# A change to a kernel

A Trainium2 kernel in raw Bass. Each change is traced through the code before it is run; then its result is given, and at the end why.

## The inputs

From the reference program:

~~~python
kernel_name = 'mk_perceiver_d2_seqx_r2_ea95c6'
~~~

The reference program's inputs, by name, type and shape:

~~~text
x: float32 [1, 512, 512]
ctx_1024: float32 [1, 8192, 512]
L0_xattn_W_q: float32 [512, 512]
L0_xattn_W_k: float32 [512, 512]
L0_xattn_W_v: float32 [512, 512]
L0_xattn_W_o: float32 [512, 512]
L0_attn_W_in: float32 [512, 512]
L0_attn_b_in: float32 [512]
L0_attn_W_out: float32 [512, 512]
L0_attn_b_out: float32 [512]
L0_attn_Wc: float32 [8, 64, 4]
L0_attn_A: float32 [8, 4, 21]
L0_attn_V: float32 [8, 4, 64]
L0_attn_base: float32 [8, 21, 64]
L0_attn_alphas: float32 [8]
L0_ffn_w1: float32 [2048, 512]
L0_ffn_conv_w: float32 [2048, 1, 3]
L0_ffn_conv_b: float32 [2048]
L0_ffn_w2: float32 [512, 2048]
L1_xattn_Wq: float32 [512, 512]
L1_xattn_bq: float32 [512]
L1_xattn_Wk: float32 [512, 512]
L1_xattn_bk: float32 [512]
L1_xattn_Wv: float32 [512, 512]
L1_xattn_bv: float32 [512]
L1_xattn_Wo: float32 [512, 512]
L1_xattn_bo: float32 [512]
L1_attn_w_q: float32 [512, 512]
L1_attn_s_q: float32 []
L1_attn_b_q: float32 [512]
L1_attn_w_k: float32 [512, 512]
L1_attn_s_k: float32 []
L1_attn_b_k: float32 [512]
L1_attn_w_v: float32 [512, 512]
L1_attn_s_v: float32 []
L1_attn_b_v: float32 [512]
L1_attn_w_o: float32 [512, 512]
L1_attn_s_o: float32 []
L1_attn_b_o: float32 [512]
L1_ffn_w_gate: int32 [1536, 512]
L1_ffn_w_up: int32 [1536, 512]
L1_ffn_w_down: int32 [512, 1536]
~~~

## The kernel

This version passes the check below. Parts that the changes do not touch are left out, as marked.

~~~python
import numpy as np
import concourse.bass as bass
import concourse.mybir as mybir
from concourse.alu_op_type import AluOpType as ALU
F32 = mybir.dt.float32
F32R = mybir.dt.float32r
BF16 = mybir.dt.bfloat16
ACT = mybir.ActivationFunctionType
AX = mybir.AxisListType
P = 128
TOK = 512
D = 512
KT = D // P
HEADS = 16
DH = D // HEADS
HPG = P // DH
CTX = 8192
CHUNK = 512
CHUNKS = CTX // CHUNK
GL = HEADS // HPG // 2
SCALE = float(1.0 / np.sqrt(np.float32(DH)))
EPS = 1e-5
FAR = 1e30
KROWS = 3 * DH + 2
def f32(ap):
    return ap.bitcast(F32)
# ... lines 27 to 55 left out
class Scope:
# ... lines 57 to 61 left out
    def sb(self, name, shape, dtype):
        return self.stack.enter_context(self.nc.sbuf_tensor(f"{self.tag}_{name}", shape, dtype))
    def psum(self, name, shape):
        return self.stack.enter_context(self.nc.psum_tensor(f"{self.tag}_{name}", shape, F32))
    def sem(self, name):
        self.sems.append(self.nc.alloc_semaphore(name=f"{self.tag}_{name}"))
        return self.sems[-1]
# ... lines 69 to 72 left out
def after(eng, done):
    for sem, count in done:
        eng.wait_ge(sem, count)
def normalise(nc, dve, act_done, s, x, normed, stats, n_done):
# ... lines 77 to 81 left out
        dve.bn_aggr(mv[:, t, :], st[:, t, :]).then_inc(n_done, 1)
    dve.wait_ge(n_done, 2 * KT)
    dve.tensor_scalar(root[:, 0, :], mv[:, :, 1], EPS, None, ALU.add).then_inc(n_done, 1)
    dve.wait_ge(act_done, 1)
    dve.reciprocal(root[:, 2, :], root[:, 1, :]).then_inc(n_done, 1)
    dve.wait_ge(n_done, 2 * KT + 2)
    for t in range(KT):
        dve.tensor_scalar(normed[:, t, :], x[:, t, :], mv[:, t, 0:1], root[:, 2, t:t + 1],
                          ALU.subtract, ALU.mult).then_inc(n_done, 1)
NORM_EPS = 2 * KT + 1
NORM_ALL = 3 * KT + 2
LAST = 15
HALF_TILES = KT // 2
# ... lines 95 to 100 stand in the diff
    before = [(c - 1, g, t) for g in (2, 3) for t in range(KT)] if c > 0 else []
    own = [(c, g, t) for g in (0, 1) for t in range(KT)] if c < CHUNKS else []
    return before, own
def quad_number(c, g, t):
    return QUADS * c + KT * g + t
class Queries:
    def __init__(self, nc, s):
        self.qs = s.sb("qs", [P, HEADS // HPG, HPG, TOK], F32R)
        self.mxc = s.sb("mxc", [P, KT, HEADS, CHUNKS], F32)
        self.keys = nc.dram_tensor("ctx_keys", (2, HEADS // HPG, P, CTX), F32).ap()
        self.values = nc.dram_tensor("ctx_values", (HEADS // HPG, CHUNKS, P, KT * P), F32).ap()
        self.bank = s.stack.enter_context(nc.psum_tensor(f"{s.tag}_bank", [P, 8, 512], F32))
def context_maxima(nc, I, keep, block):
    from contextlib import ExitStack
    ident, ident_made, Q = keep["ident"], keep["ident_made"], keep["queries"]
    qs, mxc, bank = Q.qs, Q.mxc, Q.bank
    with ExitStack() as stack:
        s = Scope(nc, stack, "cm", keep["stages"])
        wk = [s.sb(f"wk{i}", [P, KT, D], F32R) for i in range(2)]
        wv = [s.sb(f"wv{i}", [P, KT, D], F32R) for i in range(2)]
        q_hi = s.sb("q_hi", [P, KT, TOK], F32R)
        ctx_raw = s.sb("ctx_raw", [P, 2, HALF_TILES, CHUNK], F32)
# ... lines 123 to 129 stand in the diff
        ctx_in, cut_hi, cut_lo = [s.sem(f"ctx_in{i}") for i in range(2)], s.sem("cut_hi"), s.sem("cut_lo")
        normed_n, rooted, turned = s.sem("normed_n"), s.sem("rooted"), s.sem("turned")
        wq_hi, wq_lo, wk_hi, wk_lo, wv_hi, wv_lo = (s.sem(f"w{n}_{p}") for n in "qkv" for p in ("hi", "lo"))
        xt_hi, xt_lo, q_full, q_hi_n, q_lo_n, stacked = (s.sem("xt_hi"), s.sem("xt_lo"), s.sem("q_full"), s.sem("q_hi_n"),
# ... lines 134 to 140 stand in the diff
            p = Scope(nc, early, "prep", keep["stages"])
            x = p.sb("x", [P, KT, D], F32)
            raw = [p.sb(f"raw{i}", [P, KT, D], F32) for i in range(2)]
            wq = [p.sb(f"wq{i}", [P, KT, D], F32R) for i in range(2)]
            stats = p.sb("st", [P, KT, 6], F32), p.sb("mv", [P, KT, 2], F32), p.sb("root", [P, 3, KT], F32)
            xt = [p.sb(f"xt{i}", [P, KT, TOK], F32R) for i in range(2)]
            q_lo = p.sb("q_lo", [P, KT, TOK], F32R)
            @block.sync
            def _(sp):
                sp.dma_start(x[:], rows(I["x"])).then_inc(x_in, 16)
                sp.dma_start(raw[0][:], rows(I["L0_xattn_W_q"])).then_inc(wq_in, 16)
                sp.dma_start(raw[1][:], rows(I["L0_xattn_W_k"])).then_inc(wk_in, 16)
                for piece in range(2):
                    sp.dma_start(ctx_raw[:, piece], rows(I["ctxT"])[:, HALF_TILES * piece:HALF_TILES * (piece + 1), 0:CHUNK]).then_inc(ctx_in[piece], 16)
# ... lines 155 to 157 left out
                for j in range(HPG):
                    for b, part in enumerate((q_hi, q_hi, q_lo)):
                        sp.dma_start(f32(qs[DH * b:DH * b + DH, :, j, :]), f32(part[DH * j:DH * j + DH, :, :])).then_inc(stacked, 16)
            @block.scalar
            def _(act):
# ... lines 163 to 165 left out
                for k in range(KT):
                    nc.scalar.copy(wq[0][:, k, :], raw[0][:, k, :]).then_inc(wq_hi, 1)
                for k in range(KT):
                    act.wait_ge(turned, k + 1)
                    nc.scalar.copy(xt[0][:, k, :], bank[:, 4 + k, :]).then_inc(xt_hi, 1)
                act.wait_ge(wk_in, 16)
                for k in range(KT):
                    nc.scalar.copy(wk[0][:, k, :], raw[1][:, k, :]).then_inc(wk_hi, 1)
                for k in range(KT):
                    act.wait_ge(ctx_in[k // HALF_TILES], 16)
                    nc.scalar.copy(ctx[0][0][:, k, :], ctx_raw[:, k // HALF_TILES, k % HALF_TILES, :]).then_inc(cut_hi, 1)
                    act.wait_ge(q_full, k + 1)
                    nc.scalar.copy(q_hi[:, k, :], bank[:, k, :]).then_inc(q_hi_n, 1)
                act.wait_ge(wv_in, 16)
                for k in range(KT):
                    nc.scalar.copy(wv[0][:, k, :], raw[0][:, k, :]).then_inc(wv_hi, 1)
            @block.gpsimd
            def _(pool):
                for k in range(KT):
                    pool.wait_ge(wk_hi, k + 1)
                    nc.gpsimd.tensor_tensor(wk[1][:, k, :], raw[1][:, k, :], f32(wk[0][:, k, :]), ALU.subtract).then_inc(wk_lo, 1)
                for k in range(KT):
                    pool.wait_ge(cut_hi, k + 1)
                    nc.gpsimd.tensor_tensor(ctx[0][1][:, k, :], ctx_raw[:, k // HALF_TILES, k % HALF_TILES, :], f32(ctx[0][0][:, k, :]),
                                            ALU.subtract).then_inc(cut_lo, 1)
                for k in range(KT):
                    pool.wait_ge(wv_hi, k + 1)
                    nc.gpsimd.tensor_tensor(wv[1][:, k, :], raw[0][:, k, :], f32(wv[0][:, k, :]), ALU.subtract).then_inc(wv_lo, 1)
            @block.vector
            def _(dve):
                dve.wait_ge(x_in, 16)
                normalise(nc, nc.vector, rooted, p, x, x, stats, normed_n)
                for k in range(KT):
                    dve.wait_ge(wq_hi, k + 1)
                    nc.vector.tensor_tensor(wq[1][:, k, :], raw[0][:, k, :], f32(wq[0][:, k, :]), ALU.subtract).then_inc(wq_lo, 1)
                for k in range(KT):
                    dve.wait_ge(xt_hi, k + 1)
                    nc.vector.tensor_tensor(xt[1][:, k, :], bank[:, 4 + k, :], f32(xt[0][:, k, :]), ALU.subtract).then_inc(xt_lo, 1)
                for k in range(KT):
                    dve.wait_ge(q_hi_n, k + 1)
                    nc.vector.tensor_tensor(q_lo[:, k, :], bank[:, k, :], f32(q_hi[:, k, :]), ALU.subtract).then_inc(q_lo_n, 1)
            @block.tensor
            def _(pe):
                pe.wait_ge(ident_made, 2)
                pe.wait_ge(normed_n, NORM_ALL)
                for k in range(KT):
                    for t in range(KT):
                        ins = nc.tensor.transpose(bank[:, 4 + k, P * t:P * t + P], x[:, t, P * k:P * k + P], ident[:])
                    ins.then_inc(turned, 1)
                pe.wait_ge(wq_lo, KT)
                pe.wait_ge(xt_lo, KT)
                for m in range(KT):
                    cols = slice(P * m, P * m + P)
# ... lines 219 to 224 stand in the diff
            after(sp, prepared)
            for c in range(CHUNKS):
                if c + 1 < CHUNKS:
                    for piece in range(2):
                        sp.wait_ge(cut_lo, KT * c + HALF_TILES * (piece + 1))
                        sp.dma_start(ctx_raw[:, piece], rows(I["ctxT"])[:, HALF_TILES * piece:HALF_TILES * (piece + 1),
                                                                       CHUNK * (c + 1):CHUNK * (c + 2)]).then_inc(ctx_in[piece], 16)
# ... lines 232 to 280 stand in the diff
                    for quad in before[2 * m:2 * m + 2]:
                        maxima(*quad)
                    if c < CHUNKS:
                        if c == 1 and m == 0:
                            after(dve, prepared)
# ... lines 286 to 307 stand in the diff
            pe.wait_ge(q_lo_n, KT)
            for c in range(CHUNKS + 1):
                before, own = maxima_of(c)
                b = ctx[c % 2]
                for m in range(KT):
                    if c < CHUNKS:
                        if m == 0:
                            pe.wait_ge(cut_lo, KT * (c + 1))
                        if m >= 2:
                            pe.wait_ge(k_lo_n, KT * c + m - 1)
                        elif c >= 1:
                            pe.wait_ge(v_n, KT * (c - 1) + m + 3)
                        cols = slice(P * m, P * m + P)
                        for half in range(2):
                            k0 = HALF_TILES * half
                            ins = split_product(nc.tensor, bank[:, 6 + m % 2, :], lambda k: wk[0][:, k0 + k, cols], lambda k: wk[1][:, k0 + k, cols],
                                                lambda k: b[0][:, k0 + k, :], lambda k: b[1][:, k0 + k, :],
                                                steps=HALF_TILES, start=half == 0, stop=half == 1)
                            if half == 1:
                                ins.then_inc(k_full, 1)
                            for quad in before[2 * m + half:2 * m + half + 1]:
                                maxima(*quad)
                    else:
                        for quad in before[2 * m:2 * m + 2]:
                            maxima(*quad)
                if c == CHUNKS:
                    continue
                if c == 0:
                    pe.wait_ge(wv_lo, KT)
                for t in range(KT):
                    if t < 2:
                        pe.wait_ge(k_lo_n, KT * c + t + 3)
                    else:
                        pe.wait_ge(v_n, KT * c + t - 1)
                    keys = slice(P * t, P * t + P)
                    for half in range(2):
                        k0 = HALF_TILES * half
                        ins = split_product(nc.tensor, bank[:, 6 + t % 2, :], lambda k: b[0][:, k0 + k, keys], lambda k: b[1][:, k0 + k, keys],
                                            lambda k: wv[0][:, k0 + k, :], lambda k: wv[1][:, k0 + k, :],
                                            steps=HALF_TILES, start=half == 0, stop=half == 1)
                        if half == 1:
                            ins.then_inc(v_full, 1)
                        maxima(*own[2 * t + half])
def context_mixing(nc, I, keep, block):
# ... lines 352 to 358 stand in the diff
        ks = [s.sb(f"ks{i}", [P, HPG, CHUNK], F32R) for i in range(NKV)]
        v = [s.sb(f"v{i}", [P, KT, P], F32) for i in range(NKV)]
        probs = [s.sb(f"probs{i}", [P, HPG, KT, TOK], F32) for i in range(NPROBS)]
        psums = [s.sb(f"psums{i}", [P, HPG, TOK], F32) for i in range(2)]
        mx = s.sb("mx", [P, KT, P], F32)
        neg_max = s.sb("neg_max", [P, TOK], F32)
        nm = s.sb("nm", [P, 2, TOK], F32R)
        ones_at = s.sb("ones_at", [P, G, DH], F32)
        pv, sums = 6, 7
        k_in, v_in = [s.sem(f"k_in{i}") for i in range(NKV)], [s.sem(f"v_in{i}") for i in range(NKV)]
        ones_in, set_up = s.sem("ones_in"), s.sem("set_up")
        maxed, maxima_full, chained, rows_in = s.sem("maxed"), s.sem("maxima_full"), s.sem("chained"), s.sem("rows_in")
# ... lines 371 to 374 left out
        def _(sp):
            after(sp, done)
            def load(n):
                g, c = n // CHUNKS, n % CHUNKS
                cols = slice(CHUNK * c, CHUNK * (c + 1))
# ... lines 380 to 383 left out
                for b, part in enumerate((0, 1, 0)):
                    sp.dma_start(f32(ks[n % NKV][DH * b:DH * b + DH, :, :]),
                                 Q.keys[part, g].rearrange("(j d) c -> d j c", j=HPG)[:, :, cols]).then_inc(k_in[n % NKV], 16)
                if n >= NKV:
                    sp.wait_ge(pv_full, 2 * (n - NKV + 1))
                sp.dma_start(v[n % NKV][:], Q.values[g, c].rearrange("p (t d) -> p t d", t=KT)).then_inc(v_in[n % NKV], 16)
            load(0)
            sp.wait_ge(chained, 3)
            for g in range(G):
                for part in range(2):
                    r = 3 * DH + part
                    sp.dma_start(f32(qs[r:r + 1, g, :, :]), f32(nm[g:P:DH, part, :])).then_inc(rows_in, 16)
# ... lines 396 to 398 left out
        def _(pool):
# ... lines 400 to 404 left out
            for n in range(UNITS):
# ... lines 406 to 409 left out
                nc.gpsimd.tensor_tensor(out, p[:, j, 0, :], p[:, j, 1, :], ALU.add).then_inc(pool_summed, 1)
                pool.wait_ge(ring_read, 8 * n + HPG + j + 1)
                for k in (2, 3):
                    pool.wait_ge(pool_summed, 3 * n + k - 1)
                    nc.gpsimd.tensor_tensor(out, out, p[:, j, k, :], ALU.add).then_inc(pool_summed, 1)
        @block.scalar
        def _(act):
            after(act, done)
            for n in range(UNITS):
                for pair in range(2):
                    for j in range(HPG):
# ... lines 421 to 427 left out
                        nc.scalar.activation(probs[n % NPROBS][:, j, 2 * pair:2 * pair + 2, :], bank[:, b:b + 2, :], ACT.Exp,
                                             scale=SCALE).then_inc(ring_read, 1)
        @block.vector
        def _(dve):
# ... lines 432 to 440 left out
            for t in range(KT):
                nc.vector.tensor_reduce(mx[:, t, :].rearrange("p (j r) -> p j r", j=HPG)[:, :, 0:G],
                                        mxc[:, t, :, :].rearrange("p (g j) c -> p j g c", g=G), AX.X, ALU.max).then_inc(maxed, 1)
            dve.wait_ge(maxima_full, 1)
            nc.vector.tensor_scalar(neg_max[:], bank[:, 0, :], -1.0, None, ALU.mult).then_inc(chained, 1)
# ... lines 446 to 448 left out
            nc.vector.tensor_tensor(nm[:, 1, :], neg_max[:], f32(nm[:, 0, :]), ALU.subtract).then_inc(chained, 1)
            for n in range(UNITS):
# ... lines 451 to 453 left out
                for j in range(HPG - 1):
                    if j == 2 and n % CHUNKS == LAST:
                        g = n // CHUNKS
                        dve.wait_ge(pv_full, 2 * CHUNKS * (g + 1))
                        nc.vector.tensor_copy(O[:, g, :], bank[:, pv, :]).then_inc(pv_read, 1)
                    dve.wait_ge(ring_read, 8 * n + HPG + j + 1)
                    nc.vector.tensor_reduce(psums[n % 2][:, j, :], p[:, j, :, :].rearrange("p t q -> p q t"), AX.X, ALU.add).then_inc(dve_summed, 1)
            dve.wait_ge(sum_full, UNITS)
            nc.vector.tensor_copy(L[:], bank[:, sums, :]).then_inc(summed, 1)
# ... lines 463 to 465 left out
        def _(pe):
# ... lines 467 to 469 left out
            for t in range(KT):
                ins = nc.tensor.transpose(bank[:, 0, t * P:(t + 1) * P], mx[:, t, :], ident[:])
# ... lines 472 to 474 left out
            def score(i):
# ... lines 476 to 480 left out
                for k in range(2):
                    t = 2 * pair + k
                    ins = nc.tensor.matmul(bank[:, 2 * (i % RING) + k, :], ks[n % NKV][0:KROWS, j, t * P:(t + 1) * P],
                                           qs[0:KROWS, n // CHUNKS, j, :], start=True, stop=True)
                ins.then_inc(ring_full, 1)
            def add_up(n):
                pe.wait_ge(dve_summed, 3 * (n + 1))
                pe.wait_ge(pool_summed, 3 * (n + 1))
                for j in range(HPG):
                    ins = nc.tensor.matmul(bank[DH * j:DH * j + DH, sums, :], ones_at[:, n // CHUNKS, :], psums[n % 2][:, j, :],
                                           start=(n == 0), stop=(n == UNITS - 1))
                ins.then_inc(sum_full, 1)
            def mix(u):
                n, pair = u // 2, u % 2
                c = n % CHUNKS
                if pair == 0:
                    pe.wait_ge(v_in[n % NKV], 16 * (n // NKV + 1))
                    if c == 0 and n > 0:
                        pe.wait_ge(pv_read, n // CHUNKS)
                pe.wait_ge(ring_read, 4 * u + HPG)
                for k in range(2):
                    t = 2 * pair + k
                    for j in range(HPG):
                        ins = nc.tensor.matmul(bank[DH * j:DH * j + DH, pv, :], v[n % NKV][:, t, DH * j:DH * j + DH],
# ... lines 505 to 531 left out
def finish_cross(nc, I, keep):
    from contextlib import ExitStack
    O, L, spread, x = keep["O"], keep["L"], keep["spread"], keep["x"]
    with ExitStack() as stack:
# ... lines 536 to 545 left out
        block, done = keep["block"], keep["done"]
# ... lines 547 to 552 left out
        def _(act):
            after(act, done)
            act.wait_ge(w_in, 32)
            for k in range(KT):
                nc.scalar.copy(w[0][:, k, :], raw[:, k, :]).then_inc(w_hi, 1)
            for g in range(KT):
                act.wait_ge(mixed_n, g + 1)
                nc.scalar.copy(at[0][:, g, :], mixed[:, g, :]).then_inc(at_hi, 1)
        @block.gpsimd
        def _(pool):
            after(pool, done)
            for k in range(KT):
                pool.wait_ge(w_hi, k + 1)
                nc.gpsimd.tensor_tensor(w[1][:, k, :], raw[:, k, :], f32(w[0][:, k, :]), ALU.subtract).then_inc(w_lo, 1)
        @block.vector
        def _(dve):
            after(dve, done)
            nc.vector.reciprocal(L[:], L[:]).then_inc(inverted, 1)
            for g in range(KT + 1):
# ... lines 572 to 574 left out
                if g >= 1:
                    dve.wait_ge(at_hi, g)
                    nc.vector.tensor_tensor(at[1][:, g - 1, :], mixed[:, g - 1, :], f32(at[0][:, g - 1, :]), ALU.subtract).then_inc(at_lo, 1)
            for t in range(KT):
                dve.wait_ge(projected, t + 1)
                nc.vector.tensor_tensor(x[:, t, :], ps_o[:, t, :], x[:, t, :], ALU.add).then_inc(added, 1)
# ... lines 581 to 596 left out
class TernaryWeight:
# ... lines 598 to 606 left out
    def magnitudes(self, act, i):
        act.wait_ge(self.loaded, 16)
        self.nc.scalar.activation(self.pieces[1][i], self.pieces[0][i], ACT.Abs, accum_out=self.sums[:, i:i + 1]).then_inc(self.summed, 1)
# ... lines 610 to 619 left out
    def scale(self, act, i):
        act.wait_ge(self.averaged, 2)
        self.nc.scalar.activation(self.pieces[0][i], self.pieces[0][i], ACT.Copy, scale=self.inverse[:]).then_inc(self.scaled, 1)
    def round(self, eng, ops, counted, first, k):
# ... lines 624 to 627 left out
        else:
            eng.wait_ge(counted, k)
            ops.tensor_scalar(self.pieces[1][i], self.pieces[0][i], MAGIC, MAGIC, ALU.add, ALU.subtract).then_inc(counted, 1)
# ... lines 631 to 671 left out
def convolution_weights(nc, I, c, block):
# ... lines 673 to 704 left out
    def _(pool):
# ... lines 706 to 709 left out
        for j in range(2):
            for k in range(KT):
                pool.wait_ge(w_hi, KT * j + k + 1)
                nc.gpsimd.tensor_tensor(w[j][1][:, k, :], raw[:, k, :], f32(w[j][0][:, k, :]), ALU.subtract).then_inc(w_lo, 1)
    @block.scalar
    def _(act):
        act.wait_ge(w_in, 16)
        for k in range(KT):
            nc.scalar.copy(w[0][0][:, k, :], raw[:, k, :]).then_inc(w_hi, 1)
        act.wait_ge(wc_in, 16 * 8)
        nc.scalar.activation(sig[:, 0, :], alpha[:], ACT.Exp, scale=-1.0).then_inc(expd, 1)
        nc.scalar.activation(sig2[:, 0, :], alpha2[:], ACT.Exp, scale=-1.0).then_inc(expd, 1)
    @block.vector
    def _(dve):
        dve.wait_ge(expd, 2)
        nc.vector.tensor_scalar(sig[:, 0, :], sig[:, 0, :], 1.0, None, ALU.add).then_inc(gates, 1)
        nc.vector.tensor_scalar(sig2[:, 0, :], sig2[:, 0, :], 1.0, None, ALU.add).then_inc(gates, 1)
# ... lines 727 to 730 left out
        nc.vector.tensor_scalar(sig[:, 2, :], sig[:, 1, :], -1.0, 1.0, ALU.mult, ALU.add).then_inc(gates, 1)
# ... lines 732 to 737 left out
def dynamic_convolution(nc, I, keep):
# ... lines 739 to 742 left out
    with ExitStack() as stack:
# ... lines 744 to 763 left out
        block, done = keep["block"], keep["done"]
# ... lines 765 to 772 left out
        def _(pool):
# ... lines 774 to 777 left out
            for tap in range(TAPS[t]):
# ... lines 779 to 782 left out
                if tap >= 1:
# ... lines 784 to 786 left out
                    nc.gpsimd.tensor_tensor(acc[:, t, :], acc[:, t, :], term[tap % 2][:], ALU.add).then_inc(pool_sum, 1)
        @block.scalar
        def _(act):
# ... lines 790 to 792 left out
            for k in range(KT):
                act.wait_ge(turned, k + 1)
                nc.scalar.copy(xt[0][:, k, :], ps_a[:, k, :]).then_inc(xt_hi, 1)
            act.wait_ge(c.w_in, 32)
            for k in range(KT):
                nc.scalar.copy(w[1][0][:, k, :], c.raw[:, k, :]).then_inc(c.w_hi, 1)
            for i in range(w1.PIECES):
                w1.magnitudes(act, i)
            for t in range(KT):
                act.wait_ge(outer, t + 1)
                nc.scalar.copy(G[t], ps_a[:, t, :].rearrange("p (r d) -> p r d", r=RANK)).then_inc(G_n, 1)
            for t in range(KT):
                act.wait_ge(back, t + 1)
                nc.scalar.copy(xtok[:, t, :], ps_b[:, t, :]).then_inc(xtok_n, 1)
            for t in range(KT):
                act.wait_ge(flipped, t + 1)
                nc.scalar.copy(xflip[:, t, :], ps_a[:, t, :]).then_inc(xflip_n, 1)
            for i in range(w1.PIECES):
                w1.scale(act, i)
            def high_part(t):
                i = RANK * (t + 1) - 1
                act.wait_ge(acc_n, len(FIRST_TAPS) + i + 1 + min(i, len(LATER_TAPS)))
                nc.scalar.copy(at[0][:, t, :], acc[:, t, :]).then_inc(at_hi, 1)
            for i in range(KT * RANK):
# ... lines 817 to 819 left out
                nc.scalar.copy(ys[:, i % 2, :], ps_a[:, i % 2, :]).then_inc(y_read, 1)
# ... lines 821 to 824 left out
        def _(dve):
# ... lines 826 to 829 left out
            for k in range(KT):
                dve.wait_ge(xt_hi, k + 1)
                nc.vector.tensor_tensor(xt[1][:, k, :], ps_a[:, k, :], f32(xt[0][:, k, :]), ALU.subtract).then_inc(xt_lo, 1)
            for t in range(KT):
                nc.vector.tensor_tensor(x[:, t, :], x[:, t, :], b_out[:], ALU.add).then_inc(added, 1)
            for t in range(KT):
                dve.wait_ge(projected, t + 1)
                nc.vector.tensor_scalar(xp[:, t, EDGE:EDGE + TOK], ps_b[:, t, :], b_in[:, t:t + 1], None, ALU.add).then_inc(xp_n, 1)
            w1.mean(dve, ps_a[:, KT - 1, 0:1])
            def low_part(t):
                dve.wait_ge(at_hi, t + 1)
                nc.vector.tensor_tensor(at[1][:, t, :], acc[:, t, :], f32(at[0][:, t, :]), ALU.subtract).then_inc(at_lo, 1)
# ... lines 842 to 844 left out
            def base_tap(n, t, tap):
                if tap == 0:
                    nc.vector.tensor_scalar(acc[:, t, :], window(t, 0), based[:, t, 0:1], None, ALU.mult).then_inc(acc_n, 1)
                else:
                    dve.wait_ge(acc_n, n)
                    nc.vector.scalar_tensor_tensor(out=acc[:, t, :], in0=window(t, tap), scalar=based[:, t, tap:tap + 1],
                                                   in1=acc[:, t, :], op0=ALU.mult, op1=ALU.add).then_inc(acc_n, 1)
# ... lines 852 to 855 left out
            for i in range(KT * RANK):
# ... lines 857 to 863 left out
                nc.vector.tensor_tensor(acc[:, i // RANK, :], acc[:, i // RANK, :], prod[:, i % 2, :], ALU.add).then_inc(acc_n, 1)
# ... lines 865 to 873 left out
            for t in range(KT):
                dve.wait_ge(out_full, t + 1)
                dve.wait_ge(added, KT + t)
                nc.vector.tensor_tensor(x[:, t, :], ps_a[:, t, :], x[:, t, :], ALU.add).then_inc(added, 1)
# ... lines 878 to 931 left out
def ternary_ffn(nc, I, keep):
    from contextlib import ExitStack
    ident, x, ones, w1 = keep["ident"], keep["x"], keep["ones"], keep["w1"]
    with ExitStack() as stack:
# ... lines 936 to 960 left out
        block, done = keep["block"], keep["done"]
# ... lines 962 to 968 left out
        def _(pool):
            after(pool, done)
            for m in range(HT):
                pool.wait_ge(taps_n, m + 1)
                nc.gpsimd.tensor_tensor(h[:, m, :], h[:, m, :], side[m % 2][:], ALU.add).then_inc(conv_n, 1)
# ... lines 974 to 976 left out
        def _(act):
# ... lines 978 to 980 left out
            for k in range(KT):
                act.wait_ge(turned, k + 1)
                nc.scalar.copy(xqt[:, k, :], ps_a[:, k, :]).then_inc(xqt_n, 1)
            act.wait_ge(small_in, 32)
            for m in range(HT + LAG):
                if m < HT:
                    act.wait_ge(hp_n, m + 1)
                    nc.scalar.activation(h[:, m, :], hp[m % 2][:, 1:TOK + 1], ACT.Identity, bias=conv_b[:, m:m + 1],
                                         scale=conv_w[:, m, 1:2]).then_inc(y_n, 1)
                    if m >= 2:
                        act.wait_ge(conv_n, m - 1)
                    nc.scalar.activation(side[m % 2][:], hp[m % 2][:, 0:TOK], ACT.Copy, scale=conv_w[:, m, 0:1]).then_inc(y_n, 1)
# ... lines 993 to 997 left out
                elif m <= 2 * w2.PIECES:
                    if m > w2.PIECES:
                        w2.scale(act, m - w2.PIECES - 1)
        @block.vector
        def _(dve):
# ... lines 1003 to 1013 left out
            def magnitude(b):
                dve.wait_ge(silu_n, BLOCK * (b + 1))
                nc.vector.tensor_reduce(block_most[:, b, :], h[:, BLOCK * b:BLOCK * (b + 1), :].rearrange("p m t -> p t m"),
                                        AX.X, ALU.max, apply_absolute_value=True).then_inc(most_n, 1)
            dve.wait_ge(normed_n, NORM_ALL)
            for t in range(KT):
                nc.vector.tensor_reduce(q1[:, 0, t:t + 1], normed[:, t, :], AX.X, ALU.max, apply_absolute_value=True).then_inc(q_steps, 1)
# ... lines 1021 to 1028 left out
            for t in range(KT):
                nc.vector.tensor_scalar(normed[:, t, :], normed[:, t, :], -128.0, MAGIC, ALU.max, ALU.add).then_inc(xq_n, 1)
            dve.wait_ge(xq_n, 2 * KT)
            for t in range(KT):
                nc.vector.tensor_scalar(normed[:, t, :], normed[:, t, :], MAGIC, None, ALU.subtract).then_inc(xq_n, 1)
# ... lines 1034 to 1044 left out
            for m in range(HT):
# ... lines 1046 to 1049 left out
                nc.vector.scalar_tensor_tensor(out=side[m % 2][:], in0=hp[m % 2][:, 2:TOK + 2], scalar=conv_w[:, m, 2:3],
                                               in1=side[m % 2][:], op0=ALU.mult, op1=ALU.add).then_inc(taps_n, 1)
# ... lines 1052 to 1059 left out
            nc.vector.tensor_reduce(most[:], block_most[:].rearrange("p b t -> p t b"), AX.X, ALU.max).then_inc(most_n, 1)
            dve.wait_ge(most_full, 1)
            nc.vector.tensor_reduce(q2[:, 0, :], ps_b[:, 3, :].rearrange("p (t c) -> p t c", t=KT), AX.X, ALU.max).then_inc(q_steps, 1)
# ... lines 1063 to 1069 left out
            for m in range(HT + 2):
# ... lines 1071 to 1075 left out
                if m >= 2:
                    dve.wait_ge(clip_n, m - 1)
                    nc.vector.tensor_scalar(hq[:, m - 2, :], h[:, m - 2, :], MAGIC, MAGIC, ALU.add, ALU.subtract).then_inc(hq_n, 1)
            dve.wait_ge(q_steps, KT + 4 + 1 + 4 + 1)
            for t in range(KT):
                dve.wait_ge(out_full, t + 1)
                nc.vector.scalar_tensor_tensor(out=x[:, t, :], in0=ps_a[:, t, :], scalar=q2[:, 4, t:t + 1], in1=x[:, t, :],
                                               op0=ALU.mult, op1=ALU.add).then_inc(added, 1)
# ... lines 1084 to 1146 left out
def attention_projections(nc, I, keep, cfg):
# ... lines 1148 to 1150 left out
    with ExitStack() as stack:
# ... lines 1152 to 1156 left out
        if cfg.cross:
            ctx_raw = s.sb("ctx_raw", [P, KT, TOK], F32)
# ... lines 1159 to 1164 left out
        w_in, ctx_in, small_in, w_hi, w_lo = s.sem("w_in"), s.sem("ctx_in"), s.sem("small_in"), s.sem("w_hi"), s.sem("w_lo")
        normed_n, rooted, turned = s.sem("normed_n"), s.sem("rooted"), s.sem("turned")
        side_hi, side_lo, projected, whole_n = s.sem("side_hi"), s.sem("side_lo"), s.sem("projected"), s.sem("whole_n")
        v_n, cut_hi, cut_lo, ones_n = s.sem("v_n"), s.sem("cut_hi"), s.sem("cut_lo"), s.sem("ones_n")
        block, done = keep["block"], keep["done"]
        K, V, Q = range(3)
# ... lines 1171 to 1174 left out
        def _(sp):
            after(sp, done)
            for p in range(3):
                if p == Q:
                    sp.wait_ge(w_lo, KT)
                sp.dma_start(raw[p % 2][:], rows(I[cfg.w[names[p]]])).then_inc(w_in, 16)
                if p == K:
                    if cfg.cross:
                        sp.dma_start(ctx_raw[:], rows(I["ctxT"])[:, :, 0:TOK]).then_inc(ctx_in, 16)
# ... lines 1184 to 1190 left out
            for i, (tile, parts) in enumerate(((ks, (0, 1, 0)), (qs, (0, 0, 1)))):
                sp.wait_ge(cut_lo, KT * (i + 1))
                for j in range(HPG):
                    for b, part in enumerate(parts):
                        sp.dma_start(f32(tile[DH * b:DH * b + DH, :, j, :]), f32(cut[part][DH * j:DH * j + DH, :, :])).then_inc(stacked[j], 16)
        @block.gpsimd
        def _(pool):
            after(pool, done)
            nc.gpsimd.memset(f32(ks[3 * DH:P, :, :, :]), 1.0).then_inc(ones_n, 1)
            for p in range(3):
                if p == Q:
# ... lines 1202 to 1204 left out
                for k in range(KT):
                    pool.wait_ge(w_hi, KT * p + k + 1)
                    nc.gpsimd.tensor_tensor(w[p % 2][1][:, k, :], raw[p % 2][:, k, :], f32(w[p % 2][0][:, k, :]), ALU.subtract).then_inc(w_lo, 1)
        @block.scalar
        def _(act):
            after(act, done)
            def weights(p):
                act.wait_ge(w_in, 16 * (p + 1))
                if p == Q:
                    act.wait_ge(projected, KT)
                for k in range(KT):
                    nc.scalar.copy(w[p % 2][0][:, k, :], raw[p % 2][:, k, :]).then_inc(w_hi, 1)
            def cut_high(i):
# ... lines 1218 to 1220 left out
                for m in range(KT):
                    act.wait_ge(whole_n, KT * i + m + 1)
                    nc.scalar.copy(cut[0][:, m, :], whole[:, m, :]).then_inc(cut_hi, 1)
# ... lines 1224 to 1229 left out
            if cfg.cross:
                act.wait_ge(ctx_in, 16)
                for k in range(KT):
                    nc.scalar.copy(side[0][:, k, :], ctx_raw[:, k, :]).then_inc(side_hi, 1)
# ... lines 1234 to 1236 left out
            def tokens():
                if cfg.cross:
                    act.wait_ge(projected, 2 * KT)
                for k in range(KT):
                    act.wait_ge(turned, k + 1)
                    nc.scalar.copy(side[0][:, k, :], ps_t[:, k, :]).then_inc(side_hi, 1)
# ... lines 1243 to 1246 left out
            weights(Q)
# ... lines 1248 to 1251 left out
        def _(dve):
            after(dve, done)
            if cfg.cross:
                for k in range(KT):
                    dve.wait_ge(side_hi, k + 1)
                    nc.vector.tensor_tensor(side[1][:, k, :], ctx_raw[:, k, :], f32(side[0][:, k, :]), ALU.subtract).then_inc(side_lo, 1)
            normalise(nc, nc.vector, rooted, s, x, normed, stats, normed_n)
            def tokens():
                for k in range(KT):
                    dve.wait_ge(side_hi, KT * (sides - 1) + k + 1)
                    nc.vector.tensor_tensor(side[1][:, k, :], ps_t[:, k, :], f32(side[0][:, k, :]), ALU.subtract).then_inc(side_lo, 1)
            def parts(i, p):
                if i == 1:
                    dve.wait_ge(cut_hi, KT)
                for m in range(KT):
                    dve.wait_ge(projected, KT * p + m + 1)
                    if cfg.scales:
                        nc.vector.tensor_scalar(whole[:, m, :], ps_p[:, m, :], factor[:, p:p + 1], bias[:, i, m:m + 1], ALU.mult, ALU.add).then_inc(whole_n, 1)
                    else:
                        nc.vector.tensor_scalar(whole[:, m, :], ps_p[:, m, :], bias[:, i, m:m + 1], None, ALU.add).then_inc(whole_n, 1)
                for m in range(KT):
                    dve.wait_ge(cut_hi, KT * i + m + 1)
                    nc.vector.tensor_tensor(cut[1][:, m, :], whole[:, m, :], f32(cut[0][:, m, :]), ALU.subtract).then_inc(cut_lo, 1)
# ... lines 1275 to 1278 left out
            for t in range(KT):
                dve.wait_ge(projected, KT * V + t + 1)
                if cfg.scales:
                    nc.vector.scalar_tensor_tensor(out=v[:, t, :], in0=ps_p[:, t, :], scalar=factor[:, V:V + 1], in1=bias_v[:],
                                                   op0=ALU.mult, op1=ALU.add).then_inc(v_n, 1)
                else:
                    nc.vector.tensor_tensor(v[:, t, :], ps_p[:, t, :], bias_v[:], ALU.add).then_inc(v_n, 1)
# ... lines 1286 to 1320 left out
def attention_core(nc, I, keep, cfg):
# ... lines 1322 to 1328 left out
    with ExitStack() as stack:
# ... lines 1330 to 1348 left out
        max_full, max_read, maxima_full, chained, rows_in = (s.sem("max_full"), s.sem("max_read"), s.sem("maxima_full"),
# ... lines 1350 to 1353 left out
        block, done = keep["block"], keep["done"]
# ... lines 1355 to 1685 left out
def build(nc, I, out):
    from contextlib import ExitStack
    with ExitStack() as stack:
# ... lines 1689 to 1717 left out
        with ExitStack() as inner:
# ... lines 1719 to 1723 left out
            done, stored = keep["done"], keep["stages"].sem("stored")
# ... lines 1725 to 1732 left out
    I = {"x": A(a["x"]).reshape(TOK, D), "ctxT": T(A(a["ctx_1024"]).reshape(CTX, D))}
# ... lines 1734 to 1736 left out
        I[name] = T(a[name])
    for name in ("L0_attn_b_out", "L1_xattn_bv", "L1_xattn_bo", "L1_attn_b_v", "L1_attn_b_o"):
        I[name] = A(a[name])
    for name in ("L0_attn_b_in", "L0_ffn_conv_b", "L1_xattn_bq", "L1_xattn_bk", "L1_attn_b_q", "L1_attn_b_k"):
        I[name] = T(A(a[name]).reshape(-1, P))
    for name in ("L1_attn_s_q", "L1_attn_s_k", "L1_attn_s_v", "L1_attn_s_o"):
        I[name] = A(a[name]).reshape(1)
# ... lines 1744 to 1761 left out
~~~

## The check

Each version is built for the chip and then run in the instruction-level simulator with its race detector on. The run must end, and the outputs must be finite and agree with the reference within bounds. A version can fail by a data race, a semaphore race, a deadlock, NaN or inf, wrong values, a read of memory that it has not written, or a refusal by the build. The simulator fills memory that was never written with NaN and refuses most reads of bytes that still belong to an earlier tile.

## Change 1, to the kernel above

~~~diff
--- before.py
+++ after.py
@@ -95,6 +95,7 @@
 QUADS = HEADS // HPG * KT
 PAIRS = 2 * QUADS
 MX_SLOTS = 3
+HALF = CHUNK // 2
 RING, NKV, NPROBS = 3, 4, 2
 UNITS = HEADS // HPG * CHUNKS
 def maxima_of(c):
@@ -123,7 +124,7 @@
         ctx, k_cut, v = [None, None], [None, None], [None, None]
         def room(i):
             ctx[i] = [s.sb(f"ctx{i}{p}", [P, KT, CHUNK], F32R) for p in range(2)]
-            k_cut[i] = [s.sb(f"k_cut{i}{p}", [P, KT, CHUNK], F32R) for p in range(2)]
+            k_cut[i] = [s.sb(f"k_cut{i}{p}", [P, KT, CHUNK + (1 - p) * HALF], F32R) for p in range(2)]
             v[i] = s.sb(f"v{i}", [P, KT, KT, P], F32)
         room(0)
         x_in, wq_in, wk_in, wv_in = s.sem("x_in"), s.sem("wq_in"), s.sem("wk_in"), s.sem("wv_in")
@@ -134,7 +135,7 @@
                                                          s.sem("q_lo_n"), s.sem("stacked"))
         k_full, k_hi_n, k_lo_n, v_full, v_n = s.sem("k_full"), s.sem("k_hi_n"), s.sem("k_lo_n"), s.sem("v_full"), s.sem("v_n")
         k_stored, v_stored = [s.sem(f"k_stored{i}") for i in range(2)], [s.sem(f"v_stored{i}") for i in range(2)]
-        max_full, max_read = s.sem("max_full"), s.sem("max_read")
+        k_diff, max_full, max_cut, max_read = s.sem("k_diff"), s.sem("max_full"), s.sem("max_cut"), s.sem("max_read")
         Q.stored = [(stacked, 16 * 3 * HPG)] + [(n[i], count * CHUNKS // 2) for i in range(2) for n, count in ((k_stored, 32), (v_stored, 16))]
         Q.max_read = max_read
         with ExitStack() as early:
@@ -219,6 +220,7 @@
                     split_product(nc.tensor, bank[:, m, :], lambda k: wq[0][:, k, cols], lambda k: wq[1][:, k, cols],
                                   lambda k: xt[0][:, k, :], lambda k: xt[1][:, k, :]).then_inc(q_full, 1)
         room(1)
+        above = [s.sb(f"above{i}", [P, 2, HALF], F32) for i in range(MX_SLOTS)]
         prepared = [(q_lo_n, KT), (wk_lo, KT), (wv_lo, KT), (stacked, 16 * 3 * HPG)]
         @block.sync
         def _(sp):
@@ -232,49 +234,68 @@
                 for part, made in ((0, k_hi_n), (1, k_lo_n)):
                     sp.wait_ge(made, KT * (c + 1))
                     sp.dma_start(Q.keys[part].rearrange("g p c -> p g c")[:, :, CHUNK * c:CHUNK * (c + 1)],
-                                 f32(k_cut[c % 2][part][:])).then_inc(k_stored[c % 2], 16)
+                                 f32(k_cut[c % 2][part][:, :, 0:CHUNK])).then_inc(k_stored[c % 2], 16)
                 sp.wait_ge(v_n, KT * (c + 1))
                 sp.dma_start(Q.values.rearrange("g c p n -> c p g n")[c], v[c % 2][:].rearrange("p g t d -> p g (t d)")).then_inc(v_stored[c % 2], 16)
         @block.scalar
         def _(act):
-            for c in range(CHUNKS):
+            def excess(quads):
+                for quad in quads:
+                    for h in range(2):
+                        n = 2 * quad_number(*quad) + h
+                        b = 2 * (n % MX_SLOTS)
+                        act.wait_ge(max_full, n + 1)
+                        nc.scalar.activation(above[n % MX_SLOTS][:], bank[:, b:b + 2, HALF:], ACT.Relu).then_inc(max_cut, 1)
+            for c in range(CHUNKS + 1):
+                before, own = maxima_of(c)
                 for m in range(KT):
-                    if c + 1 < CHUNKS:
-                        if c == 0 and m == 0:
-                            after(act, prepared)
-                        act.wait_ge(ctx_in[m // HALF_TILES], 16 * (c + 2))
-                        if c >= 1 and m == 0:
-                            act.wait_ge(v_full, KT * c)
-                        nc.scalar.copy(ctx[(c + 1) % 2][0][:, m, :], ctx_raw[:, m // HALF_TILES, m % HALF_TILES, :]).then_inc(cut_hi, 1)
-                    act.wait_ge(k_full, KT * c + m + 1)
-                    if c >= 2 and m == 0:
-                        act.wait_ge(k_stored[c % 2], 32 * (c // 2))
-                        act.wait_ge(max_read, PAIRS * (c - 1))
-                    nc.scalar.copy(k_cut[c % 2][0][:, m, :], bank[:, 6 + m % 2, :]).then_inc(k_hi_n, 1)
+                    excess(before[2 * m:2 * m + 1])
+                    if c < CHUNKS:
+                        act.wait_ge(k_full, KT * c + m + 1)
+                        if c >= 2 and m == 0:
+                            act.wait_ge(k_stored[c % 2], 32 * (c // 2))
+                            act.wait_ge(max_read, 2 * PAIRS * (c - 1))
+                        nc.scalar.copy(k_cut[c % 2][0][:, m, 0:CHUNK], bank[:, 6 + m % 2, :]).then_inc(k_hi_n, 1)
+                    excess(before[2 * m + 1:2 * m + 2])
+                if c == CHUNKS:
+                    continue
+                if c == 0:
+                    after(act, prepared)
                 for t in range(KT):
+                    excess(own[2 * t:2 * t + 1])
                     act.wait_ge(v_full, KT * c + t + 1)
                     if c >= 2 and t == 0:
                         act.wait_ge(v_stored[c % 2], 16 * (c // 2))
                     nc.scalar.copy(v[c % 2][:, :, t, :], bank[:, 6 + t % 2, :].rearrange("p (g d) -> p g d", g=KT)).then_inc(v_n, 1)
+                    excess(own[2 * t + 1:2 * t + 2])
         @block.gpsimd
         def _(pool):
             after(pool, prepared)
-            for c in range(1, CHUNKS):
-                if c >= 2:
-                    pool.wait_ge(v_full, KT * (c - 1))
-                for k in range(KT):
-                    pool.wait_ge(cut_hi, KT * c + k + 1)
-                    nc.gpsimd.tensor_tensor(ctx[c % 2][1][:, k, :], ctx_raw[:, k // HALF_TILES, k % HALF_TILES, :],
-                                            f32(ctx[c % 2][0][:, k, :]), ALU.subtract).then_inc(cut_lo, 1)
+            for c in range(CHUNKS):
+                for k in range(KT):
+                    if c + 1 < CHUNKS:
+                        if c >= 1 and k == 0:
+                            pool.wait_ge(v_full, KT * c)
+                        raw_k, b = ctx_raw[:, k // HALF_TILES, k % HALF_TILES, :], ctx[(c + 1) % 2]
+                        pool.wait_ge(ctx_in[k // HALF_TILES], 16 * (c + 2))
+                        nc.gpsimd.tensor_copy(b[0][:, k, :], raw_k).then_inc(cut_hi, 1)
+                        pool.wait_ge(cut_hi, KT * (c + 1) + k + 1)
+                        nc.gpsimd.tensor_tensor(b[1][:, k, :], raw_k, f32(b[0][:, k, :]), ALU.subtract).then_inc(cut_lo, 1)
+                    keys = f32(k_cut[c % 2][0][:, k, 0:CHUNK])
+                    pool.wait_ge(k_hi_n, KT * c + k + 1)
+                    nc.gpsimd.tensor_tensor(k_cut[c % 2][0][:, k, CHUNK:], keys[:, 0:HALF], keys[:, HALF:], ALU.subtract).then_inc(k_diff, 1)
         @block.vector
         def _(dve):
             def maxima(c, g, t):
                 for h in range(2):
                     n = 2 * quad_number(c, g, t) + h
                     b = 2 * (n % MX_SLOTS)
-                    dve.wait_ge(max_full, n + 1)
-                    nc.vector.tensor_reduce(mxc[:, t, HPG * g + 2 * h:HPG * g + 2 * h + 2, c], bank[:, b:b + 2, :], AX.X,
-                                            ALU.max).then_inc(max_read, 1)
+                    dve.wait_ge(max_cut, n + 1)
+                    for j in range(2):
+                        head, rest = HPG * g + 2 * h + j, above[n % MX_SLOTS][:, j, :]
+                        nc.vector.tensor_tensor_reduce(out=rest, in0=bank[:, b + j, 0:HALF], in1=rest,
+                                                       scale=1.0, scalar=-FAR, op0=ALU.add, op1=ALU.max,
+                                                       accum_out=mxc[:, t, head, c:c + 1]).then_inc(max_read, 1)
             for c in range(CHUNKS + 1):
                 before, own = maxima_of(c)
                 for m in range(KT):
@@ -286,22 +307,22 @@
                         dve.wait_ge(k_hi_n, KT * c + m + 1)
                         if c >= 2 and m == 0:
                             dve.wait_ge(k_stored[c % 2], 32 * (c // 2))
-                        nc.vector.tensor_tensor(k_cut[c % 2][1][:, m, :], bank[:, 6 + m % 2, :], f32(k_cut[c % 2][0][:, m, :]),
+                        nc.vector.tensor_tensor(k_cut[c % 2][1][:, m, :], bank[:, 6 + m % 2, :], f32(k_cut[c % 2][0][:, m, 0:CHUNK]),
                                                 ALU.subtract).then_inc(k_lo_n, 1)
                 for quad in own:
                     maxima(*quad)
         @block.tensor
         def _(pe):
             def maxima(c, g, t):
-                pe.wait_ge(k_hi_n, KT * c + g + 1)
+                pe.wait_ge(k_diff, KT * c + g + 1)
                 for h in range(2):
                     n = 2 * quad_number(c, g, t) + h
                     b = 2 * (n % MX_SLOTS)
                     if n >= MX_SLOTS:
-                        pe.wait_ge(max_read, n - MX_SLOTS + 1)
+                        pe.wait_ge(max_read, 2 * (n - MX_SLOTS + 1))
                     for j in (2 * h, 2 * h + 1):
                         part = slice(DH * j, DH * j + DH)
-                        ins = nc.tensor.matmul(bank[:, b + j % 2, :], q_hi[part, g, P * t:P * t + P], k_cut[c % 2][0][part, g, :],
+                        ins = nc.tensor.matmul(bank[:, b + j % 2, :], q_hi[part, g, P * t:P * t + P], k_cut[c % 2][0][part, g, HALF:],
                                                start=True, stop=True)
                     ins.then_inc(max_full, 1)
             pe.wait_ge(wk_lo, KT)
@@ -352,7 +373,7 @@
     from contextlib import ExitStack
     ident, Q, O, L = keep["ident"], keep["queries"], keep["O"], keep["L"]
     qs, mxc, bank = Q.qs, Q.mxc, Q.bank
-    done = Q.stored + [(Q.max_read, PAIRS * CHUNKS)]
+    done = Q.stored + [(Q.max_read, 2 * PAIRS * CHUNKS)]
     G = HEADS // HPG
     with ExitStack() as stack:
         s = Scope(nc, stack, "mix", keep["stages"])
~~~

### Trace

1. Hunks in order.
 - `HALF = 256` is added.
 - `k_cut[i][0]` grows to 768 columns; `k_cut[i][1]` stays at 512.
 - Semaphores `k_diff` and `max_cut` are added.
 - `above[0..2]`, each `[P, 2, 256]` F32, comes after `room(1)`.
 - SP stores only `[:, :, 0:CHUNK]`.
 - ScalarE drops the ctx copy and gains `excess` (Relu of banks b, b+1 into `above`); its loop runs to CHUNKS inclusive, and `after(act, prepared)` moves.
 - GpSimd takes over the ctx copy (`cut_hi`) and writes columns 512:768 of `k_cut[..][0]` (`k_diff`).
 - VectorE replaces the reduce by two `tensor_tensor_reduce`, each incrementing `max_read`.
 - PE waits on `k_diff`, doubles its `max_read` threshold and streams `HALF:`.
 - `done` in the mixing doubles its count.

2. Arithmetic. Columns 256:768 are 512 wide, one bank. Bank columns 0:256 hold q·k[256:512]. Columns 256:512 hold q·(k[0:256] − k[256:512]), from `keys[:, 0:HALF], keys[:, HALF:], ALU.subtract`. Then B + relu(A − B) = max(A, B), and the `ALU.max` reduction over 256 gives the chunk maximum. The start value -1e30 is below any score. The F32R rounding of the difference moves the maximum slightly, but it serves only as the softmax shift through `nm`, common to numerator and denominator. Head index `HPG*g + 2*h + j` matches matmul `j in (2*h, 2*h+1)` into bank `b + j % 2`.

3. Operand legality. The reduce has `in0=bank[...]` in PSUM and `in1=rest` in SBUF: one PSUM tensor input, which the Trainium skill's PSUM page allows. Its shapes are [128,256] throughout, and `accum_out` is [128,1]. Output and `in1` are the same elements, with no shifted overlap, and a PSUM operand rules out the two-port split. The Relu takes [128,2,256] to the same shape. The Trainium skill's ScalarE page puts relu in every table set. GpSimd touches only SBUF. Its F32-to-F32R copy targets the dtype its subtract already writes; the Trainium skill does not say how F32R is rounded there, so a small value risk remains.

4. Space in bytes per partition. The scope holds wk 16384, wv 16384, q_hi 8192 and ctx_raw 8192. Each room is 16384 + 12288 + 8192 + 8192 = 45056. `Queries` holds 32768 + 4096 = 36864.
 - Early: 49152 + 45056 + 36864 = 131072. Prep adds x 8192, raw 16384, wq 16384, xt 16384, q_lo 8192 and stats 176 = 65712, giving 196784.
 - Late: 49152 + 90112 + 6144 + 36864 = 182272.
 Usable is about 212992. If O (8192), L (2048) and ident (512) are live early, the total is 207536, leaving 5456. `spread` and other outer tensors are in left-out lines. Early growth is only 4096. The printed lines show no overflow, but this margin is not large.

5. Does `above`, laid over prep memory, get touched too early? Its first writer is ScalarE in `excess(own[0:1])` at c=0. `before` is empty at c=0, and `after(act, prepared)` precedes the t loop. VectorE writes `rest` at c=0 before its own `after(dve, prepared)`, but first waits `max_cut >= n+1`, incremented by ScalarE after `prepared`. ScalarE's earlier c=0 writes go to `k_cut[0][0]`, in room(0), allocated outside prep. GpSimd has `after(pool, prepared)` before touching `ctx[1]`. Closed.

6. Slot ring. n=0 uses banks 0,1; n=1 uses 2,3; n=2 uses 4,5; n=3 returns to 0,1. PE at n=3 waits `max_read >= 2`, both reduces of n=0. Those followed `max_cut >= 1`, so the Relu of n=0 has finished too. The Relu of n=3 waits `max_full >= 4`, behind that PE wait, so `above[0]` is free. Last, n=511: PE waits 2*(509)=1018, everything through n=508. ScalarE and VectorE never read one slot together, since `max_cut` separates them. Bank 6/7 readers remain ordered by `k_hi_n` and `k_lo_n`. No PSUM collision.

7. `k_cut` reuse. At c=2, ScalarE waits `k_stored[0] >= 32` and `max_read >= 64`: chunk 0 gives 32 halves, 2 increments each, 64. Every chunk-0 matmul had waited `k_diff`, so GpSimd's reads of chunk 0 are done as well. GpSimd writes 512:768 of chunk 2 only after `k_hi_n >= 9`, behind that wait. At c=15 the threshold is 64*14=896, chunks 0 to 13. PE reading columns 256:512, written by ScalarE, is ordered through `k_hi_n` to GpSimd to `k_diff`. VectorE's chunk-0 read of the high part is covered by `k_stored`, since SP stores part 1 after `k_lo_n`.

8. ctx path. GpSimd at c=0, k=0 waits `ctx_in[0] >= 32`: the prep load plus SP's chunk-1 load. It copies, waits `cut_hi >= 5`, then subtracts; that wait meets the skill's warning that consecutive Pool instructions are no barrier between cores. At c=1 it waits `v_full >= 4`, so PE has finished chunk 0 in `ctx[0]`. At c=14 it waits `ctx_in >= 256`, sixteen loads. At c=15 the ctx part is skipped. SP overwrites `ctx_raw` piece 0 after `cut_lo >= 4c+2`; each such subtract waited on its own copy. Closed.

9. Could `cut_hi`, now incremented by two engines, be a semaphore race? ScalarE gives 1 to 4 in prep, and GpSimd waits for all 4 there before its first own increment. The later waits 5, 6, … are met only by GpSimd's increments. No remaining printed wait is ambiguous.

10. Deadlock by issue order. In the k phase PE does half 0, quad before[2m], half 1 (`k_full`), quad before[2m+1]. ScalarE does excess(before[2m]), `k_full`, copy, excess(before[2m+1]): the same order. In the v phase both follow own[2t], `v_full`, own[2t+1]. VectorE takes both before quads, then k_lo m. PE needs k_lo m-2 only at m≥2, which VectorE reaches after before[2m-3], already issued. At c=2 ScalarE's `max_read >= 64` needs the chunk-0 quads with g=2,3, all handled during c=1.

11. GpSimd inside the cycle. Could the ctx work in front of `k_diff` block PE? At c=1, `v_full >= 4` needs chunk-0 own quads, whose `k_diff` 1 and 2 come in GpSimd iteration 0. `ctx_in >= 48` needs SP iteration 1, behind `v_n >= 4` and `cut_lo >= 6` and 8, all from chunk 0 work or GpSimd iteration 0. PE's before quads in chunk 1 need `k_diff` 3 and 4, also iteration 0. Chunk 1 own quads need 5 and 6, after ctx work that depends on nothing from chunk 1's v phase. A middle trip, c=8, shifts every count equally. At c=16 PE, ScalarE and VectorE each walk the 8 quads of chunk 15. No cycle.

12. Handoff. Total `max_read` is 16*32*2 = 1024 = `2 * PAIRS * CHUNKS`. It implies all Relu, GpSimd differences and matmuls are complete before the mixing reuses memory. The SP slice `0:CHUNK` keeps the [128,4,512] store shape.

13. Weighing. No ordering, count, identity or operand fault was found. The riskiest new access is VectorE's in-place write of `above` over former prep memory, closed by `dve.wait_ge(max_cut, n + 1)` behind `after(act, prepared)`. The remaining risks are the unseen outer allocations and the form the builder accepts for `tensor_tensor_reduce`. The forecast is a pass.

Verdict before the run: it passes the check (chance of passing: 84 in 100).

### Result

The version passed the check. It also gave the right result on a Trainium2 chip.

## Why change 1 passed

A near version failed with a data race:

~~~text
RaceCondition: Single-core race (core 0)
WRITE(cm_larger) without proper synchronization with prior op WRITE(cm_larger) which is DVE instruction #35, but this WRITE is only synchronized with DVE instructions through #33.
Prior Instruction I-2179 : DVE TENSOR_TENSOR_REDUCE_ADD_MAX wait:S[cm_max_cut]>=1 out=[dt.float32@cm_larger_set:[[512, 128], [1, 256]], dt.float32@l0x_mxc_set:[[1024, 128], [1, 1]]] in=[dt.float32@l0x_bank_set:[[4096, 128], [1, 256]], dt.float32@cm_above0_set:[[512, 128], [1, 256]], -1000000000000000000000000000000, 1] isa_opcode=174 verify=True op_name=TENSOR_TENSOR_REDUCE_ADD_MAX rd1_en=True subdim=0 shape=CustomDveShape.TTSS imm2=0.0 row=1 perf_max=0 stateful=False 
[cut]
~~~

From that version to this one:

~~~diff
--- before.py
+++ after.py
@@ -222,5 +222,4 @@
         room(1)
         above = [s.sb(f"above{i}", [P, 2, HALF], F32) for i in range(MX_SLOTS)]
-        larger = s.sb("larger", [P, 2, HALF], F32)
         prepared = [(q_lo_n, KT), (wk_lo, KT), (wv_lo, KT), (stacked, 16 * 3 * HPG)]
         @block.sync
@@ -294,6 +293,6 @@
                     dve.wait_ge(max_cut, n + 1)
                     for j in range(2):
-                        head = HPG * g + 2 * h + j
-                        nc.vector.tensor_tensor_reduce(out=larger[:, j, :], in0=bank[:, b + j, 0:HALF], in1=above[n % MX_SLOTS][:, j, :],
+                        head, rest = HPG * g + 2 * h + j, above[n % MX_SLOTS][:, j, :]
+                        nc.vector.tensor_tensor_reduce(out=rest, in0=bank[:, b + j, 0:HALF], in1=rest,
                                                        scale=1.0, scalar=-FAR, op0=ALU.add, op1=ALU.max,
                                                        accum_out=mxc[:, t, head, c:c + 1]).then_inc(max_read, 1)
~~~

The easiest place to break is the full-width output that `tensor_tensor_reduce` must write although nobody reads it: `out=rest`, where `rest` is `above[n % MX_SLOTS][:, j, :]`. Successive halves use different slots. VectorE writes slot 0 again at n=3, and a chain orders that write: PE waits `2 * (n - MX_SLOTS + 1)` = 2 on `max_read`, its matmuls raise `max_full`, ScalarE's Relu raises `max_cut`, and VectorE waits `max_cut` >= 4.

The near version wrote `larger[:, j, :]`, one buffer for every n. The message names WRITE against WRITE on `cm_larger`. The prior reduce waits `S[cm_max_cut]>=1` and reads `cm_above0`, so it belongs to n=0. The later write is likely the same j at n=1. Its `max_cut` >= 2 carries nothing about n=0's reduces, because PE skips its `max_read` wait while n < `MX_SLOTS`. Even at n=3, the chain covers only n=0, not n=2.

The rule comes from the message: two writes of the same bytes by VectorE need a wait chain or an explicit drain between them, and queue order is not accepted. Nothing reads `larger`, so harm on a chip is unlikely (near version not run there).

The trace in hindsight. The forecast was right. Step 6 decided it: PE at n=3 waits `max_read` >= 2 before the Relu of n=3 can refill `above[0]`, and VectorE's next write there follows that Relu. It did not single out the write-after-write between two VectorE instructions, but its chain covers that pair. Step 4 rested on unseen outer allocations, and step 3 left open the rounding of GpSimd's F32R copy, while step 13 left open the builder's form of `tensor_tensor_reduce`. The pass settles that the space fits, the form is accepted and the values are within bounds; the correct chip run supports the values there too.

To carry over. When a fused reduce must also write a throwaway full-width output, check that each rewrite of those bytes is ordered by a semaphore chain after the previous write, even on one engine. Putting the output in a slot of an already guarded ring gives that order, provided the slot's old contents are no longer needed.
